# A change to a kernel

A Trainium2 kernel in raw Bass. Each change is traced through the code before it is run; then its result is given, and at the end why.

## The kernel

This version passes the check below.

~~~python
from contextlib import ExitStack
import numpy as np
import concourse.bass as bass
from concourse import mybir
F32 = mybir.dt.float32
F32R = mybir.dt.float32r
I32 = mybir.dt.int32
ALU = mybir.AluOpType
ACT = mybir.ActivationFunctionType
TABLES = 26
FEATURES = TABLES + 1
SLOTS = 32
COLUMNS = 14
PAIR_PARTS = 4
HOT = (1, 7, 13, 16, 19, 21, 23, 25)
GATHERED = tuple(i for i in range(TABLES) if i not in HOT)
GATHERS = len(GATHERED) // 2
GROUPS = tuple(range(min(4, GATHERS - n)) for n in range(0, GATHERS, 4))
EARLY = (2, 4)
FEATURE_OF = (0, *(1 + i for i in HOT), *(1 + i for i in GATHERED))
def pair_places():
    for k in range(4):
        for g in range(SLOTS):
            for i in range(PAIR_PARTS):
                c = 4 * i + k
                if g >= FEATURES or c >= COLUMNS:
                    yield 32 * k + g, i, None, False
                elif c + 1 <= g <= c + 13:
                    yield 32 * k + g, i, (c, g), False
                elif c + 14 < FEATURES and g != c + 14:
                    yield 32 * k + g, i, (min(g, c + 14), max(g, c + 14)), True
                else:
                    yield 32 * k + g, i, None, False
def dlrm_program(nc, ids, table_starts, gathered_tables, hot_ids, hot_tables, dense, w_dense, w_pairs, w2, columns,
                 late_rows, y):
    batch, dim = dense.shape
    P = 128
    tiles, units, unit = batch // P, 2, 64
    hidden1, hidden2 = w_pairs.shape[2], w2.shape[1]
    n1, n2 = hidden1 // P, hidden2 // P
    quads = 8
    halves = unit // 4 // quads
    n_hot = len(HOT)
    hot_rows = [next(r for r in range(P, 0, -1) if table.shape[0] % r == 0) for table in hot_tables]
    hot_parts = [table.shape[0] // r for table, r in zip(hot_tables, hot_rows)]
    max_parts = max(hot_parts)
    n_groups = len(GROUPS)
    ring = 6
    hot_list = [(n, c) for n in range(n_hot) for c in range(hot_parts[n])]
    act_share = [i for i, (n, c) in enumerate(hot_list) if c % 4 == 3]
    assert halves == 2 and n_groups == 3 and hidden1 == 512 and 1 + n_hot + 2 * GATHERS == FEATURES
    with ExitStack() as ctx:
        def sbuf(name, shape, dt=F32):
            return ctx.enter_context(nc.sbuf_tensor(name, shape, dt))
        def psum(name, shape):
            return ctx.enter_context(nc.psum_tensor(name, shape, F32))
        def sem(name):
            return ctx.enter_context(nc.semaphore(name))
        ids_sb = sbuf("ids_sb", [P, tiles * units, GATHERS], I32)
        starts_sb = sbuf("starts_sb", [P, GATHERS], I32)
        row_at = sbuf("row_at", [P, tiles * units, GATHERS], I32)
        rows = sbuf("rows", [P, tiles * units, GATHERS, dim])
        dense_rows = sbuf("dense_rows", [P, tiles, dim])
        whole_t = sbuf("whole_t", [P, 1 + n_hot, batch])
        features_t = sbuf("features_t", [P, P, SLOTS])
        pairs = sbuf("pairs", [P, 2, PAIR_PARTS, P])
        late_sb = sbuf("late_sb", [P, PAIR_PARTS], I32)
        w_pairs_sb = sbuf("w_pairs_sb", [P, PAIR_PARTS, hidden1])
        w_dense_sb = sbuf("w_dense_sb", [P, 2, hidden1])
        w_dense_sum = sbuf("w_dense_sum", [P, hidden1])
        w2_sb = sbuf("w2_sb", [P, n1, hidden2])
        columns_sb = sbuf("columns_sb", [P, n1 + n2 + n2])
        b1_sb, b2_sb, w3_sb = columns_sb[:, 0:n1], columns_sb[:, n1:n1 + n2], columns_sb[:, n1 + n2:n1 + 2 * n2]
        hidden1_t = sbuf("hidden1_t", [P, n1, P])
        hidden2_t = sbuf("hidden2_t", [P, n2, P])
        y_row = sbuf("y_row", [1, batch])
        ident = sbuf("ident", [P, P])
        row_ids = sbuf("row_ids", [P, n_hot, max_parts])
        hot_ids_sb = sbuf("hot_ids_sb", [P, n_hot, batch], I32)
        table_sb = sbuf("table_sb", [P, n_hot, max_parts * dim])
        table_hi = sbuf("table_hi", [P, 3, max_parts * dim], F32R)
        table_lo = sbuf("table_lo", [P, 3, max_parts * dim], F32R)
        distance = sbuf("distance", [P, batch])
        one_hot = sbuf("one_hot", [P, ring, batch], F32R)
        turn_ps = psum("turn_ps", [P, 3, 512])
        gram_ps = psum("gram_ps", [P, 2, quads, P])
        dense_ps = psum("dense_ps", [P, 512])
        ids_in, dense_in, rows_found = sem("ids_in"), sem("dense_in"), sem("rows_found")
        hot_in = [sem(f"hot_in{n}") for n in range(n_hot)]
        weights_in = sem("weights_in")
        w_dense_summed, start_zeroed = sem("w_dense_summed"), sem("start_zeroed")
        ident_zeroed, ident_made, row_ids_made = sem("ident_zeroed"), sem("ident_made"), sem("row_ids_made")
        hi_made, lo_made, distance_made = sem("hi_made"), sem("lo_made"), sem("distance_made")
        one_hot_dve, one_hot_act = sem("one_hot_dve"), sem("one_hot_act")
        one_hot_used, whole_made, dense_turned = sem("one_hot_used"), sem("whole_made"), sem("dense_turned")
        rows_in = [[sem(f"rows_in{at}_{n}") for n in range(n_groups)] for at in range(tiles * units)]
        turned = [[sem(f"turned{u}{n}") for n in range(n_groups)] for u in range(units)]
        placed_act, placed_dve, whole_placed = sem("placed_act"), sem("placed_dve"), sem("whole_placed")
        last_placed = sem("last_placed")
        gram_done, pairs_plain, pairs_whole = sem("gram_done"), sem("pairs_plain"), sem("pairs_whole")
        layer1_done, layer1_out = sem("layer1_done"), sem("layer1_out")
        layer2_done, layer2_out = sem("layer2_done"), sem("layer2_out")
        layer3_done, y_out, y_stored = sem("layer3_done"), sem("y_out"), sem("y_stored")
        n_weight_loads = 5
        act_groups, dve_groups = range(0, n_groups, 2), range(1, n_groups, 2)
        slots = features_t[:, :, :].rearrange("p b s -> p s b")
        flat_features = features_t[:, :, :].rearrange("p b s -> p (b s)")
        quad_rows = 3 * SLOTS + FEATURES
        def wait_placed(engine, t, u, n):
            if n in act_groups:
                engine.wait_ge(placed_act, (t * units + u) * len(act_groups) + n // 2 + 1)
            else:
                engine.wait_ge(placed_dve, (t * units + u) * len(dve_groups) + n // 2 + 1)
        def place(copy, u, n):
            slot = 1 + n_hot + 8 * n
            count = 2 * len(GROUPS[n])
            src = turn_ps[:, n, 0:count * unit].rearrange("p (s b) -> p s b", b=unit)
            return copy(slots[:, slot:slot + count, u * unit:(u + 1) * unit], src)
        def pair_block(t, u, half, j, k, first, count):
            at = FEATURES * j + first + k
            src = gram_ps[32 * j:32 * j + FEATURES, half, :, at:at + 4 * (count - 1) + 1:4].rearrange("p q i -> p i q")
            b = u * unit + half * quads * 4 + j
            return pairs[32 * k:32 * k + FEATURES, t % 2, 0:count, b:b + 4 * (quads - 1) + 1:4], src
        def hot_bank(n):
            return gram_ps[:, n % 2, 0:4, :].rearrange("p q c -> p (q c)")
        layer1_at = [dense_ps[:, m * P:(m + 1) * P] for m in range(n1)]
        layer2_at = [dense_ps[:, m * P:(m + 1) * P] for m in range(n2)]
        layer3_at = dense_ps[0:1, n2 * P:(n2 + 1) * P]
        last_layer1_at = [*(turn_ps[:, g, 0:P] for g in range(n_groups)), gram_ps[:, 0, 0, :]]
        last_layer2_at = [gram_ps[:, 0, 4, :], gram_ps[:, 1, 0, :]]
        last_layer3_at = gram_ps[0:1, 1, 4, :]
        y_line = y.rearrange("(o b) c -> o (b c)", o=1)
        with nc.Block() as block:
            @block.sync
            def _(sp):
                sp.dma_start(ids_sb[:, :, :], ids).then_inc(ids_in, 16)
                sp.dma_start(starts_sb[:, :], table_starts).then_inc(ids_in, 16)
                for n, table in enumerate(hot_tables):
                    sp.dma_start(hot_ids_sb[:, n, :], hot_ids[n:n + 1, :].broadcast_to([P, batch])).then_inc(hot_in[n], 16)
                    if n > 0:
                        sp.dma_start(table_sb[0:hot_rows[n], n, 0:hot_parts[n] * dim],
                                     table.rearrange("(p c) d -> p (c d)", c=hot_parts[n])).then_inc(hot_in[n], 16)
                sp.dma_start(late_sb[:, :], late_rows).then_inc(weights_in, 16)
                sp.dma_start(w_dense_sb[:, :, :], w_dense.rearrange("c p n -> p c n")).then_inc(weights_in, 16)
                sp.dma_start(w_pairs_sb[:, :, :], w_pairs).then_inc(weights_in, 16)
                sp.dma_start(w2_sb[:, :, :], w2.rearrange("(c p) n -> p c n", p=P)).then_inc(weights_in, 16)
                with sp.Fori(0, tiles) as t:
                    sp.wait_ge(y_out, t + 1)
                    sp.dma_start(y_line[:, bass.ds(t * P, P)], y_row[0:1, bass.ds(t * P, P)]).then_inc(y_stored, 16)
                sp.wait_ge(y_stored, 16 * tiles)
            @block.gpsimd
            def _(pool):
                nc.gpsimd.memset(ident[:, :], 0.0).then_inc(ident_zeroed, 1)
                for n in range(n_hot):
                    nc.gpsimd.iota(row_ids[:, n, 0:hot_parts[n]], pattern=[[1, hot_parts[n]]], base=0,
                                   channel_multiplier=hot_parts[n], allow_small_or_imprecise_dtypes=True).then_inc(row_ids_made, 1)
                pool.wait_ge(ident_zeroed, 1)
                nc.gpsimd.affine_select(out=ident[:, :], in_=ident[:, :], compare_op=ALU.not_equal, fill=1.0,
                                        base=0, pattern=[[-1, P]], channel_multiplier=1).then_inc(ident_made, 1)
                pool.wait_ge(rows_found, 1)
                for t in range(tiles):
                    for u in range(units):
                        for n, group in enumerate(GROUPS):
                            for m in group:
                                at = t * units + u
                                pool.indirect_dma_start(rows[:, at, 4 * n + m, :], None, gathered_tables,
                                                        bass.IndirectOffsetOnAxis(ap=row_at[:, at, 4 * n + m:4 * n + m + 1], axis=0)
                                                        ).then_inc(rows_in[at][n], 16)
            @block.scalar
            def _(act):
                act.dma_start(table_sb[0:hot_rows[0], 0, 0:hot_parts[0] * dim],
                              hot_tables[0].rearrange("(p c) d -> p (c d)", c=hot_parts[0])).then_inc(hot_in[0], 16)
                act.dma_start(dense_rows[:, :, :], dense.rearrange("(t p) d -> p t d", p=P)).then_inc(dense_in, 16)
                act.dma_start(columns_sb[:, :], columns).then_inc(weights_in, 16)
                def place_groups(t, u):
                    if t >= 1:
                        act.wait_ge(gram_done, ((t - 1) * units + u + 1) * halves)
                    for n in act_groups:
                        act.wait_ge(turned[u][n], t + 1)
                        place(act.copy, u, n).then_inc(placed_act, 1)
                def one_hot_part(i):
                    n, c = hot_list[i]
                    r = hot_rows[n]
                    if i >= ring:
                        act.wait_ge(one_hot_used, i - ring + 1)
                    if act_share.index(i) >= 1:
                        act.wait_ge(one_hot_act, act_share.index(i))
                    nc.scalar.activation(distance[0:r, :], hot_ids_sb[0:r, n, :], ACT.Abs, scale=-1.0,
                                         bias=row_ids[0:r, n, c:c + 1]).then_inc(distance_made, 1)
                    act.wait_ge(distance_made, act_share.index(i) + 1)
                    nc.scalar.activation(one_hot[0:r, i % ring, :], distance[0:r, :], ACT.Relu, scale=-1.0,
                                         bias=1.0).then_inc(one_hot_act, 1)
                def high_part(n):
                    act.wait_ge(hot_in[n], 32)
                    if n >= 3:
                        act.wait_ge(one_hot_used, sum(hot_parts[:n - 2]))
                    r, c = hot_rows[n], hot_parts[n] * dim
                    nc.scalar.activation(table_hi[0:r, n % 3, 0:c], table_sb[0:r, n, 0:c], ACT.Copy).then_inc(hi_made, 1)
                def copy_whole(n):
                    act.wait_ge(one_hot_used, sum(hot_parts[:n + 1]))
                    if n == n_hot - 1:
                        act.copy(features_t[:, :, n_hot], hot_bank(n)[:, 0:P]).then_inc(last_placed, 1)
                    nc.scalar.activation(whole_t[:, n + 1, :], hot_bank(n), ACT.Copy).then_inc(whole_made, 1)
                high_part(0)
                act.wait_ge(dense_turned, 1)
                nc.scalar.activation(whole_t[:, 0, :], turn_ps[:, 0, :], ACT.Copy).then_inc(whole_made, 1)
                high_part(1)
                act.wait_ge(row_ids_made, n_hot)
                for n in range(n_hot):
                    share = [i for i in act_share if hot_list[i][0] == n]
                    one_hot_part(share[0])
                    if n >= 1:
                        copy_whole(n - 1)
                    if n + 2 < n_hot:
                        high_part(n + 2)
                    for i in share[1:]:
                        one_hot_part(i)
                    if n - 1 in EARLY:
                        act.wait_ge(start_zeroed, 1)
                        place_groups(0, EARLY.index(n - 1))
                copy_whole(n_hot - 1)
                act.wait_ge(weights_in, 16 * n_weight_loads)
                def plain_pairs(t, u, half):
                    act.wait_ge(gram_done, (t * units + u) * halves + half + 1)
                    for j in range(4):
                        for k in range(4):
                            last = act.copy(*pair_block(t, u, half, j, k, 0, len(range(k, COLUMNS, 4))))
                        last.then_inc(pairs_plain, 1)
                def layer1_relu(t, at):
                    for m in range(n1):
                        if t < tiles - 1:
                            act.wait_ge(layer1_done, (t + 1) * n1)
                        else:
                            act.wait_ge(layer1_done, t * n1 + m + 1)
                        nc.scalar.activation(hidden1_t[:, m, :], at[m], ACT.Relu, bias=b1_sb[:, m:m + 1]).then_inc(layer1_out, 1)
                def layer2_relu(t, at):
                    act.wait_ge(layer2_done, t + 1)
                    for m in range(n2):
                        nc.scalar.activation(hidden2_t[:, m, :], at[m], ACT.Relu, bias=b2_sb[:, m:m + 1]).then_inc(layer2_out, 1)
                def results(t, at):
                    act.wait_ge(layer3_done, t + 1)
                    nc.scalar.activation(y_row[0:1, t * P:(t + 1) * P], at, ACT.Copy).then_inc(y_out, 1)
                for t in range(tiles):
                    plain_pairs(t, 0, 0)
                    if t >= 2:
                        results(t - 2, layer3_at)
                    if t >= 1:
                        place_groups(t, 1)
                    plain_pairs(t, 0, 1)
                    if t >= 1:
                        layer1_relu(t - 1, layer1_at)
                    plain_pairs(t, 1, 0)
                    if t + 1 < tiles:
                        place_groups(t + 1, 0)
                    plain_pairs(t, 1, 1)
                    if t >= 1:
                        layer2_relu(t - 1, layer2_at)
                layer1_relu(tiles - 1, last_layer1_at)
                results(tiles - 2, layer3_at)
                layer2_relu(tiles - 1, last_layer2_at)
                results(tiles - 1, last_layer3_at)
            @block.vector
            def _(dve):
                nc.vector.memset(features_t[:, :, FEATURES:SLOTS], 0.0).then_inc(start_zeroed, 1)
                nc.vector.memset(pairs[:, :, :, :], 0.0).then_inc(start_zeroed, 1)
                dve.wait_ge(ids_in, 32)
                starts = starts_sb[:, :].rearrange("p (o g) -> p o g", o=1).broadcast_to([P, tiles * units, GATHERS])
                nc.vector.tensor_tensor(row_at[:, :, :], ids_sb[:, :, :], starts, ALU.add).then_inc(rows_found, 1)
                dve.wait_ge(row_ids_made, n_hot)
                def place_whole(t, u):
                    dve.wait_ge(gram_done, ((t - 1) * units + u + 1) * halves)
                    b = t * P + u * unit
                    nc.vector.tensor_copy(slots[:, 0:1 + n_hot, u * unit:(u + 1) * unit],
                                          whole_t[:, :, b:b + unit]).then_inc(whole_placed, 1)
                def place_groups(t, u):
                    if t >= 1:
                        dve.wait_ge(gram_done, ((t - 1) * units + u + 1) * halves)
                    for n in dve_groups:
                        dve.wait_ge(turned[u][n], t + 1)
                        place(nc.vector.tensor_copy, u, n).then_inc(placed_dve, 1)
                def low_part(n):
                    r, c = hot_rows[n], hot_parts[n] * dim
                    dve.wait_ge(hi_made, n + 1)
                    nc.vector.tensor_tensor(table_lo[0:r, n % 3, 0:c], table_sb[0:r, n, 0:c],
                                            table_hi[0:r, n % 3, 0:c].bitcast(F32), ALU.subtract).then_inc(lo_made, 1)
                low_part(0)
                for i, (n, c) in enumerate(hot_list):
                    r = hot_rows[n]
                    if c == 0:
                        dve.wait_ge(hot_in[n], 32)
                    if i not in act_share:
                        if i >= ring:
                            dve.wait_ge(one_hot_used, i - ring + 1)
                        nc.vector.tensor_scalar(one_hot[0:r, i % ring, :], hot_ids_sb[0:r, n, :], row_ids[0:r, n, c:c + 1],
                                                None, ALU.is_equal).then_inc(one_hot_dve, 1)
                    if c == 1 and n + 1 < n_hot:
                        low_part(n + 1)
                    if c == 4 and n - 1 in EARLY:
                        dve.wait_ge(start_zeroed, 1)
                        place_groups(0, EARLY.index(n - 1))
                dve.wait_ge(weights_in, 16 * n_weight_loads)
                nc.vector.tensor_tensor(w_dense_sum[:, :], w_dense_sb[:, 0, :], w_dense_sb[:, 1, :], ALU.add).then_inc(w_dense_summed, 1)
                dve.wait_ge(whole_made, n_hot)
                nc.vector.tensor_copy(slots[:, 0:n_hot, :], whole_t[:, 0:n_hot, 0:P]).then_inc(whole_placed, 1)
                dve.wait_ge(whole_made, 1 + n_hot)
                def late_pairs(t, u, half):
                    for j in range(4):
                        dve.wait_ge(pairs_plain, ((t * units + u) * halves + half) * 4 + j + 1)
                        for k in range(4):
                            count = len(range(k, FEATURES - COLUMNS, 4))
                            dst, src = pair_block(t, u, half, j, k, COLUMNS, count)
                            late = late_sb[32 * k:32 * k + FEATURES, 0:count].rearrange("p (i o) -> p i o", o=1)
                            last = nc.vector.copy_predicated(dst, late.broadcast_to([FEATURES, count, quads]), src)
                    last.then_inc(pairs_whole, 1)
                for t in range(tiles):
                    if t >= 1:
                        place_whole(t, 1)
                    late_pairs(t, 0, 0)
                    if t >= 1:
                        place_groups(t, 1)
                    late_pairs(t, 0, 1)
                    if t + 1 < tiles:
                        place_whole(t + 1, 0)
                    late_pairs(t, 1, 0)
                    if t + 1 < tiles:
                        place_groups(t + 1, 0)
                    late_pairs(t, 1, 1)
            @block.tensor
            def _(pe):
                def transpose_groups(t, u):
                    for n, group in enumerate(GROUPS):
                        pe.wait_ge(rows_in[t * units + u][n], 16 * len(group))
                        for m in group:
                            last = nc.tensor.transpose(turn_ps[:, n, m * P:(m + 1) * P], rows[:, t * units + u, 4 * n + m, :], ident[:, :])
                        last.then_inc(turned[u][n], 1)
                def products(t, u):
                    if t == 0:
                        pe.wait_ge(whole_placed, 1)
                        pe.wait_ge(last_placed, 1)
                    else:
                        pe.wait_ge(whole_placed, 1 + (t - 1) * units + u + 1)
                    for n in range(n_groups):
                        wait_placed(pe, t, u, n)
                    for half in range(halves):
                        if t + u > 0:
                            pe.wait_ge(pairs_whole, (t * units + u - 1) * halves + half + 1)
                        for q in range(quads):
                            b = u * unit + (half * quads + q) * 4
                            last = nc.tensor.matmul(gram_ps[0:quad_rows, half, q, 0:4 * FEATURES],
                                                    flat_features[:, b * SLOTS:b * SLOTS + quad_rows],
                                                    features_t[:, b:b + 4, 0:FEATURES], start=True, stop=True)
                        last.then_inc(gram_done, 1)
                def layer1_dense(t, m, at):
                    nc.tensor.matmul(at[m], w_dense_sum[:, m * P:(m + 1) * P], whole_t[:, 0, t * P:(t + 1) * P], start=True, stop=False)
                def layer1_pairs(t, m, at):
                    pe.wait_ge(pairs_whole, (t + 1) * units * halves)
                    for i in range(PAIR_PARTS):
                        last = nc.tensor.matmul(at[m], w_pairs_sb[:, i, m * P:(m + 1) * P], pairs[:, t % 2, i, :],
                                                start=False, stop=(i == PAIR_PARTS - 1))
                    last.then_inc(layer1_done, 1)
                def layer2(t, at):
                    pe.wait_ge(layer1_out, (t + 1) * n1)
                    for m in range(n2):
                        for i in range(n1):
                            last = nc.tensor.matmul(at[m], w2_sb[:, i, m * P:(m + 1) * P],
                                                    hidden1_t[:, i, :], start=(i == 0), stop=(i == n1 - 1))
                    last.then_inc(layer2_done, 1)
                def layer3(t, at):
                    pe.wait_ge(layer2_out, (t + 1) * n2)
                    for i in range(n2):
                        last = nc.tensor.matmul(at, w3_sb[:, i:i + 1], hidden2_t[:, i, :], start=(i == 0), stop=(i == n2 - 1))
                    last.then_inc(layer3_done, 1)
                pe.wait_ge(ident_made, 1)
                pe.wait_ge(dense_in, 16)
                for t in range(tiles):
                    last = nc.tensor.transpose(turn_ps[:, 0, t * P:(t + 1) * P], dense_rows[:, t, :], ident[:, :])
                last.then_inc(dense_turned, 1)
                for i, (n, c) in enumerate(hot_list):
                    r = hot_rows[n]
                    if c == 0:
                        pe.wait_ge(lo_made, n + 1)
                        if n >= 2:
                            pe.wait_ge(whole_made, n)
                    if i in act_share:
                        pe.wait_ge(one_hot_act, act_share.index(i) + 1)
                    else:
                        pe.wait_ge(one_hot_dve, i + 1 - len([a for a in act_share if a < i]))
                    nc.tensor.matmul(hot_bank(n), table_hi[0:r, n % 3, c * dim:(c + 1) * dim],
                                     one_hot[0:r, i % ring, :], start=(c == 0), stop=False)
                    nc.tensor.matmul(hot_bank(n), table_lo[0:r, n % 3, c * dim:(c + 1) * dim],
                                     one_hot[0:r, i % ring, :], start=False, stop=(c == hot_parts[n] - 1)).then_inc(one_hot_used, 1)
                    if c == hot_parts[n] - 1 and n in EARLY:
                        u = EARLY.index(n)
                        pe.wait_ge(whole_made, 1)
                        if u == 1:
                            for g in range(n_groups):
                                wait_placed(pe, 0, 0, g)
                        transpose_groups(0, u)
                pe.wait_ge(whole_made, 1 + n_hot)
                pe.wait_ge(w_dense_summed, 1)
                for t in range(tiles):
                    products(t, 0)
                    if t >= 2:
                        layer3(t - 2, layer3_at)
                    if t >= 1:
                        transpose_groups(t, 1)
                        if t >= 2:
                            pe.wait_ge(y_out, t - 1)
                        for m in range(n1):
                            layer1_dense(t - 1, m, layer1_at)
                            layer1_pairs(t - 1, m, layer1_at)
                    products(t, 1)
                    if t + 1 < tiles:
                        transpose_groups(t + 1, 0)
                    if t >= 1:
                        layer2(t - 1, layer2_at)
                pe.wait_ge(pairs_whole, tiles * units * halves - 1)
                for m in range(n1):
                    layer1_dense(tiles - 1, m, last_layer1_at)
                for m in range(n1):
                    layer1_pairs(tiles - 1, m, last_layer1_at)
                layer3(tiles - 2, layer3_at)
                for i in range(n1):
                    pe.wait_ge(layer1_out, (tiles - 1) * n1 + i + 1)
                    for m in range(n2):
                        last = nc.tensor.matmul(last_layer2_at[m], w2_sb[:, i, m * P:(m + 1) * P],
                                                hidden1_t[:, i, :], start=(i == 0), stop=(i == n1 - 1))
                last.then_inc(layer2_done, 1)
                layer3(tiles - 1, last_layer3_at)
def kernel(**inputs):
    import numpy as _np
    import concourse.bacc as _bacc
    from concourse import mybir as _mybir
    from concourse.bass_utils import run_bass_kernel_spmd as _run
    nc = _bacc.Bacc("TRN2", target_bir_lowering=False, num_devices=1)
    arrays = {}
    def give(name, a):
        a = _np.ascontiguousarray(a)
        arrays[f"in_{name}"] = a
        return nc.dram_tensor(f"in_{name}", a.shape, _mybir.dt.from_np(a.dtype), kind="ExternalInput").ap()
    w1 = _np.asarray(inputs["W_top1"])
    dim = inputs["r_dense_features"].shape[1]
    pair_row = {}
    for a in range(FEATURES):
        for b in range(a + 1, FEATURES):
            pair_row[a, b] = dim + len(pair_row)
    w_pairs = _np.zeros((128, PAIR_PARTS, w1.shape[1]), w1.dtype)
    late_rows = _np.zeros((128, PAIR_PARTS), _np.int32)
    for p, i, pair, late in pair_places():
        if pair is not None:
            w_pairs[p, i] = w1[pair_row[tuple(sorted(FEATURE_OF[s] for s in pair))]]
            late_rows[p, i] = late
    w_dense = _np.stack([w1[:dim], w1[dim + len(pair_row):]])
    columns = _np.concatenate([_np.asarray(inputs[n]).reshape(-1, 128).T for n in ("b_top1", "b_top2", "W_top3")], axis=1)
    tables = [_np.asarray(inputs[f"tbl_{i}"]) for i in range(TABLES)]
    ids = _np.asarray(inputs["ids"])
    gather_ids = ids[:, list(GATHERED)].reshape(-1, 64, GATHERS, 2).transpose(3, 1, 0, 2).reshape(128, -1, GATHERS)
    starts = _np.cumsum([0] + [tables[i].shape[0] for i in GATHERED])[:-1].astype(_np.int32)
    table_starts = _np.repeat(starts.reshape(GATHERS, 2).T, 64, axis=0)
    args = [
        give("ids", gather_ids),
        give("table_starts", table_starts),
        give("gathered_tables", _np.concatenate([tables[i] for i in GATHERED])),
        give("hot_ids", ids.T[list(HOT)]),
        [give(f"tbl_{i}", tables[i]) for i in HOT],
        give("dense", inputs["r_dense_features"]),
        give("w_dense", w_dense),
        give("w_pairs", w_pairs),
        give("w2", inputs["W_top2"]),
        give("columns", columns),
        give("late_rows", late_rows),
    ]
    y = nc.dram_tensor("y", (inputs["ids"].shape[0], 1), _mybir.dt.float32, kind="ExternalOutput").ap()
    dlrm_program(nc, *args, y)
    r = _run(nc, [arrays], core_ids=[0])
    return r.results[0]["y"]
~~~

## The check

Each version is built for the chip and then run in the instruction-level simulator with its race detector on. The run must end, and the outputs must be finite and agree with the reference within bounds. A version can fail by a data race, a semaphore race, a deadlock, NaN or inf, wrong values, a read of memory that it has not written, or a refusal by the build. The simulator fills memory that was never written with NaN and refuses most reads of bytes that still belong to an earlier tile.

## Change 1, to the kernel above

~~~diff
--- before.py
+++ after.py
@@ -12,7 +12,7 @@
 SLOTS = 32
 COLUMNS = 14
 PAIR_PARTS = 4
-HOT = (1, 7, 13, 16, 19, 21, 23, 25)
+HOT = (1, 7, 13, 16, 19, 21)
 GATHERED = tuple(i for i in range(TABLES) if i not in HOT)
 GATHERS = len(GATHERED) // 2
 GROUPS = tuple(range(min(4, GATHERS - n)) for n in range(0, GATHERS, 4))
@@ -31,7 +31,7 @@
                     yield 32 * k + g, i, (min(g, c + 14), max(g, c + 14)), True
                 else:
                     yield 32 * k + g, i, None, False
-def dlrm_program(nc, ids, table_starts, gathered_tables, hot_ids, hot_tables, dense, w_dense, w_pairs, w2, columns,
+def dlrm_program(nc, ids, gathered_tables, hot_ids, hot_tables, dense, w_dense, w_pairs, w2, columns,
                  late_rows, y):
     batch, dim = dense.shape
     P = 128
@@ -45,7 +45,7 @@
     hot_parts = [table.shape[0] // r for table, r in zip(hot_tables, hot_rows)]
     max_parts = max(hot_parts)
     n_groups = len(GROUPS)
-    ring = 6
+    ring = 8
     hot_list = [(n, c) for n in range(n_hot) for c in range(hot_parts[n])]
     act_share = [i for i, (n, c) in enumerate(hot_list) if c % 4 == 3]
     assert halves == 2 and n_groups == 3 and hidden1 == 512 and 1 + n_hot + 2 * GATHERS == FEATURES
@@ -56,8 +56,7 @@
             return ctx.enter_context(nc.psum_tensor(name, shape, F32))
         def sem(name):
             return ctx.enter_context(nc.semaphore(name))
-        ids_sb = sbuf("ids_sb", [P, tiles * units, GATHERS], I32)
-        starts_sb = sbuf("starts_sb", [P, GATHERS], I32)
+        ids_sb = sbuf("ids_sb", [P, tiles * units + 1, GATHERS], I32)
         row_at = sbuf("row_at", [P, tiles * units, GATHERS], I32)
         rows = sbuf("rows", [P, tiles * units, GATHERS, dim])
         dense_rows = sbuf("dense_rows", [P, tiles, dim])
@@ -72,7 +71,7 @@
         columns_sb = sbuf("columns_sb", [P, n1 + n2 + n2])
         b1_sb, b2_sb, w3_sb = columns_sb[:, 0:n1], columns_sb[:, n1:n1 + n2], columns_sb[:, n1 + n2:n1 + 2 * n2]
         hidden1_t = sbuf("hidden1_t", [P, n1, P])
-        hidden2_t = sbuf("hidden2_t", [P, n2, P])
+        hidden2_t = sbuf("hidden2_t", [P, 2, n2, P])
         y_row = sbuf("y_row", [1, batch])
         ident = sbuf("ident", [P, P])
         row_ids = sbuf("row_ids", [P, n_hot, max_parts])
@@ -80,7 +79,7 @@
         table_sb = sbuf("table_sb", [P, n_hot, max_parts * dim])
         table_hi = sbuf("table_hi", [P, 3, max_parts * dim], F32R)
         table_lo = sbuf("table_lo", [P, 3, max_parts * dim], F32R)
-        distance = sbuf("distance", [P, batch])
+        distance = sbuf("distance", [P, 2, batch])
         one_hot = sbuf("one_hot", [P, ring, batch], F32R)
         turn_ps = psum("turn_ps", [P, 3, 512])
         gram_ps = psum("gram_ps", [P, 2, quads, P])
@@ -99,7 +98,7 @@
         last_placed = sem("last_placed")
         gram_done, pairs_plain, pairs_whole = sem("gram_done"), sem("pairs_plain"), sem("pairs_whole")
         layer1_done, layer1_out = sem("layer1_done"), sem("layer1_out")
-        layer2_done, layer2_out = sem("layer2_done"), sem("layer2_out")
+        layer2_done, layer2_out, layer2_out_dve = sem("layer2_done"), sem("layer2_out"), sem("layer2_out_dve")
         layer3_done, y_out, y_stored = sem("layer3_done"), sem("y_out"), sem("y_stored")
         n_weight_loads = 5
         act_groups, dve_groups = range(0, n_groups, 2), range(1, n_groups, 2)
@@ -111,6 +110,11 @@
                 engine.wait_ge(placed_act, (t * units + u) * len(act_groups) + n // 2 + 1)
             else:
                 engine.wait_ge(placed_dve, (t * units + u) * len(dve_groups) + n // 2 + 1)
+        def split_columns(n):
+            c = hot_parts[n] * dim
+            return [slice(0, c // 2), slice(c // 2, c)] if n == 0 else [slice(0, c)]
+        def pieces_made(n):
+            return sum(len(split_columns(before)) for before in range(n))
         def place(copy, u, n):
             slot = 1 + n_hot + 8 * n
             count = 2 * len(GROUPS[n])
@@ -134,7 +138,6 @@
             @block.sync
             def _(sp):
                 sp.dma_start(ids_sb[:, :, :], ids).then_inc(ids_in, 16)
-                sp.dma_start(starts_sb[:, :], table_starts).then_inc(ids_in, 16)
                 for n, table in enumerate(hot_tables):
                     sp.dma_start(hot_ids_sb[:, n, :], hot_ids[n:n + 1, :].broadcast_to([P, batch])).then_inc(hot_in[n], 16)
                     if n > 0:
@@ -144,10 +147,12 @@
                 sp.dma_start(w_dense_sb[:, :, :], w_dense.rearrange("c p n -> p c n")).then_inc(weights_in, 16)
                 sp.dma_start(w_pairs_sb[:, :, :], w_pairs).then_inc(weights_in, 16)
                 sp.dma_start(w2_sb[:, :, :], w2.rearrange("(c p) n -> p c n", p=P)).then_inc(weights_in, 16)
-                with sp.Fori(0, tiles) as t:
+                with sp.Fori(0, tiles - 2) as t:
                     sp.wait_ge(y_out, t + 1)
                     sp.dma_start(y_line[:, bass.ds(t * P, P)], y_row[0:1, bass.ds(t * P, P)]).then_inc(y_stored, 16)
-                sp.wait_ge(y_stored, 16 * tiles)
+                sp.wait_ge(y_out, tiles)
+                sp.dma_start(y_line[:, (tiles - 2) * P:], y_row[0:1, (tiles - 2) * P:]).then_inc(y_stored, 16)
+                sp.wait_ge(y_stored, 16 * (tiles - 1))
             @block.gpsimd
             def _(pool):
                 nc.gpsimd.memset(ident[:, :], 0.0).then_inc(ident_zeroed, 1)
@@ -181,21 +186,23 @@
                 def one_hot_part(i):
                     n, c = hot_list[i]
                     r = hot_rows[n]
+                    at = act_share.index(i)
+                    if at >= 2:
+                        act.wait_ge(one_hot_act, at - 1)
+                    nc.scalar.activation(distance[0:r, at % 2, :], hot_ids_sb[0:r, n, :], ACT.Abs, scale=-1.0,
+                                         bias=row_ids[0:r, n, c:c + 1]).then_inc(distance_made, 1)
                     if i >= ring:
                         act.wait_ge(one_hot_used, i - ring + 1)
-                    if act_share.index(i) >= 1:
-                        act.wait_ge(one_hot_act, act_share.index(i))
-                    nc.scalar.activation(distance[0:r, :], hot_ids_sb[0:r, n, :], ACT.Abs, scale=-1.0,
-                                         bias=row_ids[0:r, n, c:c + 1]).then_inc(distance_made, 1)
-                    act.wait_ge(distance_made, act_share.index(i) + 1)
-                    nc.scalar.activation(one_hot[0:r, i % ring, :], distance[0:r, :], ACT.Relu, scale=-1.0,
+                    act.wait_ge(distance_made, at + 1)
+                    nc.scalar.activation(one_hot[0:r, i % ring, :], distance[0:r, at % 2, :], ACT.Relu, scale=-1.0,
                                          bias=1.0).then_inc(one_hot_act, 1)
                 def high_part(n):
                     act.wait_ge(hot_in[n], 32)
                     if n >= 3:
                         act.wait_ge(one_hot_used, sum(hot_parts[:n - 2]))
-                    r, c = hot_rows[n], hot_parts[n] * dim
-                    nc.scalar.activation(table_hi[0:r, n % 3, 0:c], table_sb[0:r, n, 0:c], ACT.Copy).then_inc(hi_made, 1)
+                    r = hot_rows[n]
+                    for own in split_columns(n):
+                        nc.scalar.activation(table_hi[0:r, n % 3, own], table_sb[0:r, n, own], ACT.Copy).then_inc(hi_made, 1)
                 def copy_whole(n):
                     act.wait_ge(one_hot_used, sum(hot_parts[:n + 1]))
                     if n == n_hot - 1:
@@ -233,10 +240,10 @@
                         else:
                             act.wait_ge(layer1_done, t * n1 + m + 1)
                         nc.scalar.activation(hidden1_t[:, m, :], at[m], ACT.Relu, bias=b1_sb[:, m:m + 1]).then_inc(layer1_out, 1)
-                def layer2_relu(t, at):
+                def layer2_relu(t, at, parts=range(n2)):
                     act.wait_ge(layer2_done, t + 1)
-                    for m in range(n2):
-                        nc.scalar.activation(hidden2_t[:, m, :], at[m], ACT.Relu, bias=b2_sb[:, m:m + 1]).then_inc(layer2_out, 1)
+                    for m in parts:
+                        nc.scalar.activation(hidden2_t[:, t % 2, m, :], at[m], ACT.Relu, bias=b2_sb[:, m:m + 1]).then_inc(layer2_out, 1)
                 def results(t, at):
                     act.wait_ge(layer3_done, t + 1)
                     nc.scalar.activation(y_row[0:1, t * P:(t + 1) * P], at, ACT.Copy).then_inc(y_out, 1)
@@ -244,28 +251,29 @@
                     plain_pairs(t, 0, 0)
                     if t >= 2:
                         results(t - 2, layer3_at)
+                    plain_pairs(t, 0, 1)
+                    if t == 0:
+                        place_groups(1, 0)
                     if t >= 1:
                         place_groups(t, 1)
-                    plain_pairs(t, 0, 1)
-                    if t >= 1:
                         layer1_relu(t - 1, layer1_at)
                     plain_pairs(t, 1, 0)
-                    if t + 1 < tiles:
+                    if 1 <= t < tiles - 1:
                         place_groups(t + 1, 0)
                     plain_pairs(t, 1, 1)
                     if t >= 1:
                         layer2_relu(t - 1, layer2_at)
                 layer1_relu(tiles - 1, last_layer1_at)
+                layer2_relu(tiles - 1, last_layer2_at, range(n2 - 1))
                 results(tiles - 2, layer3_at)
-                layer2_relu(tiles - 1, last_layer2_at)
                 results(tiles - 1, last_layer3_at)
             @block.vector
             def _(dve):
                 nc.vector.memset(features_t[:, :, FEATURES:SLOTS], 0.0).then_inc(start_zeroed, 1)
                 nc.vector.memset(pairs[:, :, :, :], 0.0).then_inc(start_zeroed, 1)
-                dve.wait_ge(ids_in, 32)
-                starts = starts_sb[:, :].rearrange("p (o g) -> p o g", o=1).broadcast_to([P, tiles * units, GATHERS])
-                nc.vector.tensor_tensor(row_at[:, :, :], ids_sb[:, :, :], starts, ALU.add).then_inc(rows_found, 1)
+                dve.wait_ge(ids_in, 16)
+                starts = ids_sb[:, tiles * units:, :].broadcast_to([P, tiles * units, GATHERS])
+                nc.vector.tensor_tensor(row_at[:, :, :], ids_sb[:, 0:tiles * units, :], starts, ALU.add).then_inc(rows_found, 1)
                 dve.wait_ge(row_ids_made, n_hot)
                 def place_whole(t, u):
                     dve.wait_ge(gram_done, ((t - 1) * units + u + 1) * halves)
@@ -279,10 +287,11 @@
                         dve.wait_ge(turned[u][n], t + 1)
                         place(nc.vector.tensor_copy, u, n).then_inc(placed_dve, 1)
                 def low_part(n):
-                    r, c = hot_rows[n], hot_parts[n] * dim
-                    dve.wait_ge(hi_made, n + 1)
-                    nc.vector.tensor_tensor(table_lo[0:r, n % 3, 0:c], table_sb[0:r, n, 0:c],
-                                            table_hi[0:r, n % 3, 0:c].bitcast(F32), ALU.subtract).then_inc(lo_made, 1)
+                    r = hot_rows[n]
+                    for piece, own in enumerate(split_columns(n)):
+                        dve.wait_ge(hi_made, pieces_made(n) + piece + 1)
+                        nc.vector.tensor_tensor(table_lo[0:r, n % 3, own], table_sb[0:r, n, own],
+                                                table_hi[0:r, n % 3, own].bitcast(F32), ALU.subtract).then_inc(lo_made, 1)
                 low_part(0)
                 for i, (n, c) in enumerate(hot_list):
                     r = hot_rows[n]
@@ -316,40 +325,48 @@
                     if t >= 1:
                         place_whole(t, 1)
                     late_pairs(t, 0, 0)
+                    late_pairs(t, 0, 1)
                     if t >= 1:
                         place_groups(t, 1)
-                    late_pairs(t, 0, 1)
                     if t + 1 < tiles:
                         place_whole(t + 1, 0)
+                    if t == 0:
+                        place_groups(1, 0)
                     late_pairs(t, 1, 0)
-                    if t + 1 < tiles:
+                    if 1 <= t < tiles - 1:
                         place_groups(t + 1, 0)
                     late_pairs(t, 1, 1)
+                dve.wait_ge(layer2_done, tiles)
+                nc.vector.tensor_scalar(hidden2_t[:, (tiles - 1) % 2, n2 - 1, :], last_layer2_at[n2 - 1], b2_sb[:, n2 - 1:n2], 0.0,
+                                        ALU.add, ALU.max).then_inc(layer2_out_dve, 1)
             @block.tensor
             def _(pe):
-                def transpose_groups(t, u):
-                    for n, group in enumerate(GROUPS):
+                def transpose_groups(t, u, groups=range(n_groups)):
+                    for n in groups:
+                        group = GROUPS[n]
                         pe.wait_ge(rows_in[t * units + u][n], 16 * len(group))
                         for m in group:
                             last = nc.tensor.transpose(turn_ps[:, n, m * P:(m + 1) * P], rows[:, t * units + u, 4 * n + m, :], ident[:, :])
                         last.then_inc(turned[u][n], 1)
-                def products(t, u):
-                    if t == 0:
-                        pe.wait_ge(whole_placed, 1)
-                        pe.wait_ge(last_placed, 1)
+                def products(t, u, half):
+                    if half == 0:
+                        if t == 0:
+                            pe.wait_ge(whole_placed, 1)
+                            pe.wait_ge(last_placed, 1)
+                        else:
+                            pe.wait_ge(whole_placed, 1 + (t - 1) * units + u + 1)
+                        for n in range(n_groups):
+                            wait_placed(pe, t, u, n)
+                    if t + u > 0:
+                        pe.wait_ge(pairs_whole, (t * units + u - 1) * halves + half + 1)
                     else:
-                        pe.wait_ge(whole_placed, 1 + (t - 1) * units + u + 1)
-                    for n in range(n_groups):
-                        wait_placed(pe, t, u, n)
-                    for half in range(halves):
-                        if t + u > 0:
-                            pe.wait_ge(pairs_whole, (t * units + u - 1) * halves + half + 1)
-                        for q in range(quads):
-                            b = u * unit + (half * quads + q) * 4
-                            last = nc.tensor.matmul(gram_ps[0:quad_rows, half, q, 0:4 * FEATURES],
-                                                    flat_features[:, b * SLOTS:b * SLOTS + quad_rows],
-                                                    features_t[:, b:b + 4, 0:FEATURES], start=True, stop=True)
-                        last.then_inc(gram_done, 1)
+                        pe.wait_ge(whole_made, n_hot + half)
+                    for q in range(quads):
+                        b = u * unit + (half * quads + q) * 4
+                        last = nc.tensor.matmul(gram_ps[0:quad_rows, half, q, 0:4 * FEATURES],
+                                                flat_features[:, b * SLOTS:b * SLOTS + quad_rows],
+                                                features_t[:, b:b + 4, 0:FEATURES], start=True, stop=True)
+                    last.then_inc(gram_done, 1)
                 def layer1_dense(t, m, at):
                     nc.tensor.matmul(at[m], w_dense_sum[:, m * P:(m + 1) * P], whole_t[:, 0, t * P:(t + 1) * P], start=True, stop=False)
                 def layer1_pairs(t, m, at):
@@ -365,10 +382,10 @@
                             last = nc.tensor.matmul(at[m], w2_sb[:, i, m * P:(m + 1) * P],
                                                     hidden1_t[:, i, :], start=(i == 0), stop=(i == n1 - 1))
                     last.then_inc(layer2_done, 1)
-                def layer3(t, at):
-                    pe.wait_ge(layer2_out, (t + 1) * n2)
+                def layer3(t, at, of_act=n2):
+                    pe.wait_ge(layer2_out, t * n2 + of_act)
                     for i in range(n2):
-                        last = nc.tensor.matmul(at, w3_sb[:, i:i + 1], hidden2_t[:, i, :], start=(i == 0), stop=(i == n2 - 1))
+                        last = nc.tensor.matmul(at, w3_sb[:, i:i + 1], hidden2_t[:, t % 2, i, :], start=(i == 0), stop=(i == n2 - 1))
                     last.then_inc(layer3_done, 1)
                 pe.wait_ge(ident_made, 1)
                 pe.wait_ge(dense_in, 16)
@@ -377,10 +394,10 @@
                 last.then_inc(dense_turned, 1)
                 for i, (n, c) in enumerate(hot_list):
                     r = hot_rows[n]
-                    if c == 0:
-                        pe.wait_ge(lo_made, n + 1)
-                        if n >= 2:
-                            pe.wait_ge(whole_made, n)
+                    if c == 0 and n >= 2:
+                        pe.wait_ge(whole_made, n)
+                    if c in (0, hot_parts[0] // 2):
+                        pe.wait_ge(lo_made, pieces_made(n) + 1 if c == 0 else pieces_made(n + 1))
                     if i in act_share:
                         pe.wait_ge(one_hot_act, act_share.index(i) + 1)
                     else:
@@ -396,37 +413,50 @@
                             for g in range(n_groups):
                                 wait_placed(pe, 0, 0, g)
                         transpose_groups(0, u)
-                pe.wait_ge(whole_made, 1 + n_hot)
                 pe.wait_ge(w_dense_summed, 1)
+                rows_before = [None, (2,2,2), (2,2,2), (3,3,4)]
+                soon = range(n_groups)
                 for t in range(tiles):
-                    products(t, 0)
+                    products(t, 0, 0)
                     if t >= 2:
                         layer3(t - 2, layer3_at)
-                    if t >= 1:
-                        transpose_groups(t, 1)
+                    products(t, 0, 1)
+                    if t >= 1:
                         if t >= 2:
                             pe.wait_ge(y_out, t - 1)
                         for m in range(n1):
+                            for g in range(n_groups):
+                                if m == rows_before[t][g]:
+                                    transpose_groups(t, 1, [g])
                             layer1_dense(t - 1, m, layer1_at)
                             layer1_pairs(t - 1, m, layer1_at)
-                    products(t, 1)
-                    if t + 1 < tiles:
-                        transpose_groups(t + 1, 0)
+                        for g in range(n_groups):
+                            if rows_before[t][g] == n1:
+                                transpose_groups(t, 1, [g])
+                    else:
+                        transpose_groups(1, 0)
+                    products(t, 1, 0)
+                    products(t, 1, 1)
+                    if 1 <= t < tiles - 1:
+                        transpose_groups(t + 1, 0, soon if t == 1 else soon[:-1])
                     if t >= 1:
                         layer2(t - 1, layer2_at)
+                    if 1 <= t < tiles - 1:
+                        transpose_groups(t + 1, 0, () if t == 1 else soon[-1:])
                 pe.wait_ge(pairs_whole, tiles * units * halves - 1)
                 for m in range(n1):
                     layer1_dense(tiles - 1, m, last_layer1_at)
                 for m in range(n1):
                     layer1_pairs(tiles - 1, m, last_layer1_at)
-                layer3(tiles - 2, layer3_at)
                 for i in range(n1):
                     pe.wait_ge(layer1_out, (tiles - 1) * n1 + i + 1)
                     for m in range(n2):
                         last = nc.tensor.matmul(last_layer2_at[m], w2_sb[:, i, m * P:(m + 1) * P],
                                                 hidden1_t[:, i, :], start=(i == 0), stop=(i == n1 - 1))
                 last.then_inc(layer2_done, 1)
-                layer3(tiles - 1, last_layer3_at)
+                layer3(tiles - 2, layer3_at)
+                pe.wait_ge(layer2_out_dve, 1)
+                layer3(tiles - 1, last_layer3_at, of_act=n2 - 1)
 def kernel(**inputs):
     import numpy as _np
     import concourse.bacc as _bacc
@@ -458,8 +488,7 @@
     starts = _np.cumsum([0] + [tables[i].shape[0] for i in GATHERED])[:-1].astype(_np.int32)
     table_starts = _np.repeat(starts.reshape(GATHERS, 2).T, 64, axis=0)
     args = [
-        give("ids", gather_ids),
-        give("table_starts", table_starts),
+        give("ids", _np.concatenate([gather_ids, table_starts[:, None]], axis=1)),
         give("gathered_tables", _np.concatenate([tables[i] for i in GATHERED])),
         give("hot_ids", ids.T[list(HOT)]),
         [give(f"tbl_{i}", tables[i]) for i in HOT],
~~~

### Trace

1. Hunks in order.
- `HOT` loses 23 and 25: `n_hot` = 6, `GATHERS` = 10, `GROUPS` sizes 4, 4, 2; shapes of `rows`, `whole_t`, slots.
- `table_starts` folded into `ids_sb` row `tiles * units`; `ids_in` 32 to 16.
- `ring` 6 to 8; `hidden2_t` and `distance` doubled; new `layer2_out_dve`.
- `split_columns`, `pieces_made`: table 0 in two pieces; `hi_made`, `lo_made`.
- Sync: last two tiles stored in one DMA; `y_out`, `y_stored`.
- `one_hot_part`, `high_part`, `low_part` rewritten.
- ACT and DVE loops: `place_groups` moved; new DVE tail reading `last_layer2_at[1]`.
- PE: `products` per half; `pe.wait_ge(whole_made, 1 + n_hot)` removed; transposes into `turn_ps` moved; tail reordered.

2. Shapes. The assert gives 1 + 6 + 20 = 27. The `whole_t` copy from `turn_ps[:, 0, :]` fixes batch = 512, so tiles = 4, matching the four entries of `rows_before`. `place` slots are 7..14, 15..22, 23..26; group 2 reads 256 columns. Space: `rows` grows by 8 × dim × 4 bytes, `one_hot` by 4 KiB, `distance` 2 KiB, `hidden2_t` 1 KiB; `whole_t` and `hot_ids_sb` shrink 4 KiB each, `table_sb` by two tables. `max_parts` is not printed, so no total can be formed.

3. `ids_sb`: one DMA writes all 9 rows, `dve.wait_ge(ids_in, 16)` precedes the add. Host shape (128, 9, 10) fits.

4. Table pieces. `pieces_made` runs 0, 2, 3, 4. PE waits `lo_made` ≥ 1 at (0,0), ≥ 2 at c = `hot_parts[0] // 2`, ≥ `pieces_made(n) + 1` afterwards. Is part c < parts/2 inside the first piece? Yes; for an odd count the straddling part is c = parts // 2, which waits for both. `low_part` waits `hi_made` per piece. Slot reuse of `table_lo` follows `hi_made`, itself behind `one_hot_used`.

5. `distance[at % 2]` is rewritten after `one_hot_act` ≥ at − 1, the Relu of at − 2. The ring wait stands directly before the write to `one_hot`. Both closed by those lines.

6. `EARLY` = (2, 4) with six tables: PE transposes (0,0) after table 2 and (0,1) after table 4; ACT and DVE place at n = 3 and n = 5, both inside `range(6)`. The DVE placement needs c == 4 in tables of index 3 and 5, which keep their place in `HOT`.

7. Removed `whole_made` wait: may `products(0,0,half)` overwrite a bank still read? Half 0 writes `gram_ps[:, 0]`, where `hot_bank(4)` lives; it waits `whole_made` ≥ 6 (dense plus tables 0..4). Half 1 holds `hot_bank(5)` and waits ≥ 7. `last_placed` covers slot 6. `plain_pairs(0,0,0)` follows `copy_whole(5)` on ACT and reads other banks. Closed.

8. Tile 0, `turn_ps`. `transpose_groups(1, 0)` now precedes `products(0,1,·)`, so it runs before `wait_placed(pe, 0, 1, n)`. Has the (0,1) data left `turn_ps`? ACT groups 0, 2: `place_groups(0, 1)` sits before `copy_whole(5)`, whose increments PE waits on (`last_placed`, `whole_made` ≥ 7). DVE group 1: its copy precedes the `w_dense_sum` add and the `whole_placed` copy, both waited on by PE. The Trainium skill, page "PSUM — Partial Sum Buffer", states these queues are strict FIFO and that engine-attached increments fire on completion; PE waits on increments of later instructions in those queues. Closed on that statement.

9. Placement of (1,0). ACT waits `gram_done` ≥ 2, then `turned[0][n]` ≥ 2, and writes samples 0..63. `products(0,1,·)` read samples 64..127; the stationary read spans 3·32 + 27 elements, four samples. Disjoint. Counter order per engine remains (0,0), (0,1), (1,0), (1,1), (2,0), so `wait_placed` values hold.

10. `transpose_groups(t, 1, [g])` for t ≥ 1 follows `products(t,0,0)`, which waited for placement (t,0). `transpose_groups(t+1, 0)` follows `products(t,1,0)`, which waited for (t,1). At t = 3, groups 0, 1 go at m = 3 and group 2 at `n1` = 4. Every group is transposed once.

11. Can the delayed group deadlock at t = 2? PE order: `products(2,1,·)`, transposes (3,0) groups 0, 1, `layer2(1)`, then group 2. ACT order: `layer1_relu(1)`, `plain_pairs(2,1,0)`, `place_groups(3,0)` blocking on `turned[0][2]` ≥ 4. `layer2(1)` needs `layer1_out` ≥ 8, made earlier by `layer1_relu(1)`. `products(2,1,1)` needs `pairs_whole` ≥ 10, from `late_pairs(2,0,1)`, earlier on DVE. No cycle.

12. Unit 1, t = 1. ACT: `plain_pairs(1,0,1)`, then `place_groups(1,1)` needs `turned[1][n]` ≥ 2, issued at m = 2 in the layer-1 loop. `layer1_pairs(0)` needs `pairs_whole` ≥ 4, done in tile 0. ACT then relus after `layer1_done` ≥ 4. For t = 2, `pe.wait_ge(y_out, 1)` needs `results(0)`, after `plain_pairs(2,0,0)` and `layer3(0)`, which needs `layer2_relu(0)` from t = 1. All reachable. Transposes between accumulation groups touch `turn_ps` banks only, leaving the `dense_ps` bits alone.

13. `layer3(t-2)` between halves writes `dense_ps` after `layer2_out`; `results` reads after `layer3_done`; the next write waits `y_out`. `pairs[t % 2]` reuse: `plain_pairs(t,0,0)` needs `gram_done` from a matmul issued after `layer1_pairs(t-2)`.

14. Tail, layer 1. `last_layer1_at` writes `turn_ps` after `products(3,1,0)` waited for placement (3,1), and `gram_ps[:,0,0]` after `pairs_whole` ≥ 15. `hidden1_t` rewrite waits `layer1_done` ≥ 13, issued after `layer2(2)`.

15. Tail, layer 2. Outputs: `gram_ps[:,0,4]` (second bank) and `gram_ps[:,1,0]` (third bank), written after `pairs_whole` ≥ 16. With `layer2_done` ≥ 4, ACT reads the second bank and DVE the third: different banks. They write `hidden2_t[:,1,0]` and `[:,1,1]`. The earlier reader `layer3(1)` ran before on PE; earlier writer `layer2_relu(1)` is ordered through `layer2_out` ≥ 4. `b2_sb` is covered by the DVE `weights_in` wait. The DVE operand is one PSUM tensor, an SBUF pointer scalar and an immediate; the Trainium skill, page "PSUM — Partial Sum Buffer", allows one PSUM tensor input.

16. Tail, layer 3. `layer3(2)` waits `layer2_out` ≥ 6, reads `hidden2_t[:,0]`, writes `dense_ps`, last read by `layer2_relu(2)`. `layer3(3)` waits `layer2_out_dve` ≥ 1 and `layer2_out` ≥ 7; ACT's total is 2+2+2+1 = 7. It writes the fourth gram bank while ACT may read `dense_ps`. `results(2)`, `results(3)` wait 3 and 4.

17. Stores: loop t = 0, 1 wait `y_out` 1, 2; the last waits 4 and covers columns 256..511; three DMAs give 48 = 16 × 3.

18. Weighing. No certain fault was found. The riskiest new access is `transpose_groups(1, 0)` overwriting `turn_ps` before `wait_placed(pe, 0, 1, n)`; it is closed by `pe.wait_ge(whole_placed, 1)` and `pe.wait_ge(whole_made, n_hot + half)` on later instructions of the FIFO queues. A data race there and SBUF space are the remaining possibilities. The forecast is a pass.

Verdict before the run: it passes the check (chance of passing: 72 in 100).

### Result

The version passed the check.

## Why change 1 passed

A near version failed with a data race:

~~~text
RaceCondition: Single-core race (core 0)
WRITE(hidden2_t) without proper synchronization with prior op READ(hidden2_t) which is PE instruction #426, but this WRITE is only synchronized with PE instructions through #424.
Prior Instruction I-1857 :  PE Matmult out=[dt.float32@dense_ps_set+256:[[512, 1], [1, 128]]] in=[dt.float32@hidden2_t_set+128:[[256, 128], [1, 128]], dt.float32@columns_sb_set+7:[[8, 128], [1, 1]]] start_tensor_calc=False stop_tensor_calc=True tile_size=(128, 32) tile_position=(0, 0)  update:S[layer3_done]++1
[cut]
~~~

From that version to this one:

~~~diff
--- before.py
+++ after.py
@@ -17,5 +17,5 @@
 GATHERS = len(GATHERED) // 2
 GROUPS = tuple(range(min(4, GATHERS - n)) for n in range(0, GATHERS, 4))
-EARLY = (1, 4)
+EARLY = (2, 4)
 FEATURE_OF = (0, *(1 + i for i in HOT), *(1 + i for i in GATHERED))
 def pair_places():
@@ -72,5 +72,5 @@
         b1_sb, b2_sb, w3_sb = columns_sb[:, 0:n1], columns_sb[:, n1:n1 + n2], columns_sb[:, n1 + n2:n1 + 2 * n2]
         hidden1_t = sbuf("hidden1_t", [P, n1, P])
-        hidden2_t = sbuf("hidden2_t", [P, n2, P])
+        hidden2_t = sbuf("hidden2_t", [P, 2, n2, P])
         y_row = sbuf("y_row", [1, batch])
         ident = sbuf("ident", [P, P])
@@ -244,5 +244,5 @@
                     act.wait_ge(layer2_done, t + 1)
                     for m in parts:
-                        nc.scalar.activation(hidden2_t[:, m, :], at[m], ACT.Relu, bias=b2_sb[:, m:m + 1]).then_inc(layer2_out, 1)
+                        nc.scalar.activation(hidden2_t[:, t % 2, m, :], at[m], ACT.Relu, bias=b2_sb[:, m:m + 1]).then_inc(layer2_out, 1)
                 def results(t, at):
                     act.wait_ge(layer3_done, t + 1)
@@ -338,5 +338,5 @@
                     late_pairs(t, 1, 1)
                 dve.wait_ge(layer2_done, tiles)
-                nc.vector.tensor_scalar(hidden2_t[:, n2 - 1, :], last_layer2_at[n2 - 1], b2_sb[:, n2 - 1:n2], 0.0,
+                nc.vector.tensor_scalar(hidden2_t[:, (tiles - 1) % 2, n2 - 1, :], last_layer2_at[n2 - 1], b2_sb[:, n2 - 1:n2], 0.0,
                                         ALU.add, ALU.max).then_inc(layer2_out_dve, 1)
             @block.tensor
@@ -386,5 +386,5 @@
                     pe.wait_ge(layer2_out, t * n2 + of_act)
                     for i in range(n2):
-                        last = nc.tensor.matmul(at, w3_sb[:, i:i + 1], hidden2_t[:, i, :], start=(i == 0), stop=(i == n2 - 1))
+                        last = nc.tensor.matmul(at, w3_sb[:, i:i + 1], hidden2_t[:, t % 2, i, :], start=(i == 0), stop=(i == n2 - 1))
                     last.then_inc(layer3_done, 1)
                 pe.wait_ge(ident_made, 1)
~~~

The most fragile place is `hidden2_t` in the tail. The change issues `layer3(tiles - 2, layer3_at)` after `last.then_inc(layer2_done, 1)`. The last tile's writers, `layer2_relu(tiles - 1, ...)` on ACT and the new `tensor_scalar` on DVE, wait only for `layer2_done` ≥ 4, so nothing orders them against that read.

The deciding rule is in the message: a write by another engine needs a wait that covers the earlier read. The Trainium skill, page "Trainium Architecture — The Big Picture", agrees that engines synchronize only through semaphores.

`hidden2_t = sbuf("hidden2_t", [P, 2, n2, P])` with the index `t % 2` removes the overlap. Tile 2 is read from slot 0 and tile 3 is written to slot 1. The previous reader of slot 1, `layer3(1)`, is issued before the matmul that brings `layer2_done` to 4.

The near version had one slot. I-1857 writes `dense_ps_set+256` (`layer3_at`), reads `hidden2_t_set+128` and `columns_sb_set+7` (i = 1) and updates `layer3_done`: a final layer-3 matmul, likely tile 2's. The writer is cut from the message. It is likely the DVE `tensor_scalar`, which writes part 1, with #424 the matmul carrying `layer2_done`.

The original kernel was safe with one slot because `layer3(tiles - 2, ...)` was issued before the last layer-2 matmuls.

The trace in hindsight. Steps 15 and 16 decided it: tile 3 is written to `hidden2_t[:,1,0]` and `[:,1,1]` while `layer3(2)` reads `hidden2_t[:,0]`. Neither step asked whether those accesses are ordered; they are not, and step 18 ranked the `turn_ps` overwrite as riskiest instead.

Step 2 left the space total open, and step 6 rested on unprinted table shapes for c == 4. The pass settles both. Step 8 inferred that an earlier ACT or DVE copy is complete from a later instruction's increment, whereas the cited page states only queue order and that an increment fires when its own instruction completes. The race detector accepted it; on the chip it is not run.

To carry over. When a change moves a consumer past the instruction that increments a semaphore, list every writer released by that count. Check that each one either targets another slot of the consumer's input buffer or waits for the moved read.
